# A change to a kernel

A Trainium2 kernel in raw Bass. Each change is traced through the code before it is run; then its result is given, and at the end why.

## The inputs

From the reference program:

~~~python
kernel_name = 'mk_adj_preln_d4_adj_r2_5a9217'
~~~

The reference program's inputs, by name, type and shape:

~~~text
x: float32 [2048, 128]
adj: float32 [2048, 2048]
L0_gnn_weight: float32 [128, 128]
L0_gnn_att_weight: float32 [4, 64]
L2_gnn_W: float32 [3, 128, 128]
L3_gnn_W: float32 [128, 128]
L3_gnn_a: float32 [1, 256]
~~~

## The kernel

This version passes the check below. Parts that the changes do not touch are left out, as marked.

~~~python
import math
import concourse.bass as bass
from concourse import mybir
from contextlib import ExitStack
F32 = mybir.dt.float32
F32R = mybir.dt.float32r
I32 = mybir.dt.int32
BF16 = mybir.dt.bfloat16
ALU = mybir.AluOpType
ACT = mybir.ActivationFunctionType
AX_X = mybir.AxisListType.X
P = 128
N = 2048
T = N // P
D = 128
H = 4
F = D // H
F1 = F + 1
HALF = N // 2
HT = T // 2
GT = 4
NG = T // GT
# ... lines 23 to 28 left out
CHUNKS = ((0, 6), (6, 13), (13, 16))
HP = P // 2
JW = CHUNKS[2][0]
NC = len(CHUNKS)
# ... lines 33 to 38 left out
def gnn_stack(nc, x, adj, w0, att0, w2, w3, a3, out):
    ctx = ExitStack()
    with ctx:
        def at(name, kb, shape, dt=F32):
            return nc.alloc_sbuf_tensor_at(name, shape, dt, offset=int((kb + LOW) * KB))
        def sem(name):
            return ctx.enter_context(nc.semaphore(name))
        A = at("A", 0, [P, T, N], BF16)
        ATr = at("ATr", 0, [P, T, HALF], F32R)
        AT = at("AT", 64, [P, T, N], BF16)
# ... lines 49 to 51 left out
        B = 144.5
# ... lines 53 to 71 left out
        O = at("O", B + 57, [P, T, H, F1])
        pmcol, p2col, c2col = (at(name, B + 65.5 + 0.25 * k, [P, H, T]) for k, name in enumerate(("pmcol", "p2col", "c2col")))
        Oc = at("Oc", 136, [P, T, H, F1])
        slots = at("slots", B + 48, [P, T, T])
# ... lines 76 to 85 stand in the diff
        some = at("some", B + 54.75, [P, T, T], BF16)
        whp = at("whp", B + 55.25, [P, T, 3, WC], BF16)
        Os = at("Os", B + 29, [P, T, H, F1])
        accs = [at(f"accs_{b}", B + 15.375 + 6.03125 * b, [P, GT, PC]) for b in range(2)]
# ... lines 90 to 121 left out
        denc = [at(f"denc_{b}", 24 * b, [P, NC - 1, N]) for b in range(2)]
        denw = [at(f"denw_{b}", 24 * b + 16, [P, HALF]) for b in range(2)]
        qBw = at("qBw", 199, [P, HALF])
# ... lines 125 to 131 stand in the diff
        t3 = e3[:, :, 2]
        cr2 = at("cr2", 203.375, [P, T, 2])
        q3 = at("q3", 203.5, [P, T])
        um3 = at("um3", 203.5625, [P, T])
        rp = at("rp", 203.625, [P, T, 2, 3], BF16)
        last3 = at("last3", 203.8125, [P, NC, 2])
        rest2 = at("rest2", 203.84375, [P, T, 2])
        ATc3 = [at(f"ATc3_{b}", 196 + 1.5 * b, [P, NC, P]) for b in range(2)]
        tc = [at(f"tc_{b}", 136 + 2 * b, [P, BANK]) for b in range(2)]
        top = [(LOW + 212.5) * KB]
        def const(name, shape, dt=F32):
            size = 1
            for n in shape[1:]:
                size *= n
            size = -(-size * (2 if dt == BF16 else 4) // 32) * 32
            t = nc.alloc_sbuf_tensor_at(name, shape, dt, offset=int(top[0]))
            top[0] += size
            return t
        ident = const("ident", [P, P])
        identb = const("identb", [P, P], BF16)
        ones = const("ones", [P, P])
        zeros = const("zeros", [P, P], BF16)
        onesb = const("onesb", [P, P], BF16)
        slotb = const("slotb", [P, T, T], BF16)
        iota = const("iota", [P, P], BF16)
# ... lines 157 to 162 stand in the diff
        dense = const("dense", [P, 1], I32)
        W3 = const("W3", [P, D + 2])
        a3B = const("a3B", [P, 2, D])
        W2 = const("W2", [P, 3, D])
# ... lines 167 to 175 left out
        tcol = const("tcol", [P, T, H])
# ... lines 177 to 190 left out
        bank = [ctx.enter_context(nc.psum_tensor(f"bank{i}", [P, BANK], F32)) for i in range(8)]
# ... lines 192 to 205 left out
        proj_banks = sem("proj_banks")
        proj_ready = sem("proj_ready")
# ... lines 208 to 225 left out
        choice = sem("choice")
        g_ready = sem("g_ready")
        gathered = sem("gathered")
        w_copied = sem("w_copied")
        e_copied = sem("e_copied")
        exp0_ready = sem("exp0_ready")
        tau_bank = sem("tau_bank")
# ... lines 233 to 247 stand in the diff
        exp3_ready = sem("exp3_ready")
        qt_ready = sem("qt_ready")
# ... lines 250 to 252 left out
        t_ready = sem("t_ready")
        own3_ready = sem("own3_ready")
        yd_ready = sem("yd_ready")
        att3_ready = sem("att3_ready")
        att3_used = sem("att3_used")
        un3_kept = sem("un3_kept")
# ... lines 259 to 272 left out
        mm_bank = sem("mm_bank")
# ... lines 274 to 276 left out
        acc_used = sem("acc_used")
# ... lines 278 to 297 left out
        x_final = sem("x_final")
        passed = sem("passed")
# ... lines 300 to 306 stand in the diff
        def choose(engine, layer, by_slots, over_all):
            first = layer == 0
            engine.wait_ge(choice, 2 if first else 3)
            flag = engine.alloc_register(f"dense_{layer}_" + str(engine.engine).split(".")[-1])
            engine.reg_load(flag, (dense if first else dense3)[0:1, 0:1])
            with engine.If_ne(flag, 0):
                over_all()
            with engine.Else():
                by_slots()
# ... lines 316 to 323 left out
        def within(it, ahead):
            return not isinstance(it, int) or 0 <= it + ahead < T
# ... lines 326 to 337 left out
        def steps(engine, lead, follow, turn=None):
# ... lines 339 to 354 left out
        def _(sp):
            sp.dma_start(X[:, :, :], x.rearrange("(t p) f -> p t f", p=P)).then_inc(x_loaded, 16)
            def load(it, b):
                sp.dma_start(a32[b][:, :], adj[bass.ds(it * P, P), :]).then_inc(a_loaded[b], 16)
            for b in range(4):
                load(b, b)
            with sp.Fori(1, NG) as g:
                for b in range(4):
                    sp.wait_ge(a_ready, 4 * g + b - 3)
                    load(4 * g + b, b)
            sp.wait_ge(tau_turned, 1)
            sp.dma_start(tau[:, :], tauT[:, :]).then_inc(tau_stored, 16)
            sp.wait_ge(tau_stored, 16)
            def by_slots():
                for it in range(T):
                    if it >= 2:
# ... lines 371 to 377 stand in the diff
                sp.wait_ge(x_final, q + 1)
                sp.dma_start(outT[:, ts, :], X[:, ts, :]).then_inc(stored, 16)
            sp.wait_ge(stored, 16 * NG)
        @block.gpsimd
        def _(pool):
            for free, count in CREDIT.items():
                pool.sem_inc(free, count)
# ... lines 385 to 387 left out
            nc.gpsimd.memset(WH[:, :, :, F:F1], 1.0).then_inc(const_ready, 1)
# ... lines 389 to 394 left out
            nc.gpsimd.tensor_copy(identb[:, :], ident[:, :]).then_inc(const_ready, 1)
# ... lines 396 to 434 left out
            def over_all():
# ... lines 436 to 439 left out
                with pool.Fori(0, 2) as g:
                    for e in range(2):
                        h = 2 * g + e
                        pool.wait_ge(oT_ready, 4 * g + 2 * e + 2)
                        nc.gpsimd.tensor_copy(whc[e][:, :, :], WH[:, :, bass.ds(h, 1), :].rearrange("p t o f -> p t (o f)")).then_inc(cur_ready, 1)
                        nc.gpsimd.tensor_copy(cc[e][:, :], c1col[:, bass.ds(h, 1), :].rearrange("p o t -> p (o t)")).then_inc(cur_ready, 1)
                        nc.gpsimd.tensor_copy(cc2[e][:, :], c2col[:, bass.ds(h, 1), :].rearrange("p o t -> p (o t)")).then_inc(cur_ready, 1)
                        for half in range(2):
                            for k in range(4):
                                col = (pmcol, p2col)[k // 2]
                                t0 = HT * half + 4 * (k % 2)
                                diagonal(diag[k % 2], col[:, bass.ds(h, 1), t0:t0 + 4].rearrange("p o t -> p (o t)"),
# ... lines 452 to 458 stand in the diff
                pool.wait_ge(var_ready, NG * layer + q + 1)
                nc.gpsimd.tensor_tensor(rstd[:, ts], var[:, ts], power[:, ts], ALU.pow).then_inc(rstd_ready, 1)
            def even_tile(t, done):
                pool.wait_ge(mm_bank, done)
                nc.gpsimd.tensor_copy(Ar[t % 4][:, :, :], AT[:, :, t * P:t * P + P]).then_inc(ar_even, 1)
# ... lines 464 to 471 left out
            def t_diagonal(q):
                pool.wait_ge(exp3_ready, q + 1)
                diagonal(diag3[q % 2], t3[:, slice(GT * q, GT * q + GT)], 48 + q)
            rstd_group(3, NG - 1)
            for q in range(NG):
                t_diagonal(q)
# ... lines 478 to 483 stand in the diff
                for k in range(8):
                    diagonal(diag3[k % 2], (c3, r3)[k // 4][:, 4 * (k % 4):4 * (k % 4) + 4], n0 + k)
                pool.wait_ge(bc_bank, n0 + 8)
                pool.wait_ge(bc_copied, n0 + 8)
                def z_step(jt, s=None):
                    for q in range(2):
# ... lines 490 to 493 left out
                        nc.gpsimd.tensor_tensor(zb[q][:, :, :],
                                                cB3[:, bass.ds(jt * P, P)].unsqueeze(1).to_broadcast([P, HT, P]),
                                                r3[:, HT * q:HT * q + HT].unsqueeze(2).to_broadcast([P, HT, P]),
                                                ALU.add).then_inc(z_ready, 1)
                def lo_step(s, jt, b):
                    for q in range(2):
                        pool.wait_ge(den_ready, 2 * s + q + 1)
                        qs = slice(HT * q, HT * q + HT)
                        nc.gpsimd.tensor_tensor(den_lo[b][:, qs, :], zb[q][:, :, :], den_hi[b][:, qs, :].bitcast(F32),
                                                ALU.subtract).then_inc(lo_ready, 1)
# ... lines 504 to 515 left out
            def by_slots3():
                pool.wait_ge(num3_bank, 4 * (T - 1) + 8)
# ... lines 518 to 521 left out
        def _(act):
# ... lines 523 to 559 left out
            def over_all():
                act.wait_ge(tau_stored, 16)
                for n in range(16):
                    act.wait_ge(bc_bank, n + 1)
                    nc.scalar.copy(cB[n // 4][:, (n % 4) * BANK:(n % 4 + 1) * BANK], bank[4 + n % 2][:, :]).then_inc(bc_copied, 1)
                with act.Fori(0, 2) as g:
                    for e in range(2):
                        for half in range(2):
                            u = 4 * g + 2 * e + half
                            for k in range(4):
# ... lines 570 to 572 left out
                                nc.scalar.copy((pmB, p2B)[k // 2][:, lo:lo + BANK], bank[4 + k % 2][:, :]).then_inc(bc_copied, 1)
# ... lines 574 to 582 left out
                            nc.scalar.copy(oT[half][:, 0:BANK], bank[2 * half][0:F1, :])
                            nc.scalar.copy(oT[half][:, BANK:HALF], bank[2 * half + 1][0:F1, :]).then_inc(oT_ready, 1)
            def slot_copies(it, b):
                act.wait_ge(gathered, it + 3)
# ... lines 587 to 592 stand in the diff
                act.wait_ge(pc_used, it + 5)
                if not isinstance(it, int):
                    apart(act)
                nc.scalar.copy(Oc[:, bass.ds(it, 1), :, :].rearrange("p o h f -> p (o h f)"),
                               bank[7][:, 0:H * F1]).then_inc(oc_copied, 1)
            def previous_output(it, b):
                if not isinstance(it, int) or it > 0:
                    copy_output(it - 1)
# ... lines 601 to 606 stand in the diff
                for q in range(NG):
                    act.wait_ge(acc_used, NG * number + q + 1)
                    with act.Fori(0, GT // 2) as g:
                        for b in range(2):
                            act.wait_ge(mm_bank, T * number + GT * q + 2 * g + b + 1)
# ... lines 612 to 621 left out
            def odd_tile(t, done):
                act.wait_ge(mm_bank, done)
                nc.scalar.copy(Ar[t % 4][:, :, :], AT[:, :, t * P:t * P + P]).then_inc(ar_odd, 1)
            def wide_products(dst, number, turned=None, projected=None):
                for t in (1, 3):
                    odd_tile(t, T * number + (0 if number != 2 else t - 3))
                for q in range(NG):
                    act.wait_ge(acc_used, NG * number + q + 1)
# ... lines 630 to 654 left out
            def projected3(q):
# ... lines 656 to 660 left out
                nc.scalar.activation(q3[:, ts].unsqueeze(2), XW[:, ts, D:D + 1], ACT.Exp, scale=0.99).then_inc(q3_ready, 1)
# ... lines 662 to 676 left out
            for q in range(NG):
                act.wait_ge(bc_bank, 48 + q + 1)
                nc.scalar.copy(tB3[:, q * BANK:q * BANK + BANK], bank[6 - 4 * (q % 2)][:, :]).then_inc(bc_copied, 1)
            def broadcast_copies(n0):
                act.wait_ge(bc_copied, n0)
                for k in range(8):
                    act.wait_ge(bc_bank, n0 + k + 1)
# ... lines 684 to 689 stand in the diff
                    for q in range(2):
                        z = zb[q][:, :, :]
# ... lines 692 to 694 left out
                        nc.scalar.copy(den_hi[b][:, HT * q:HT * q + HT, :], z).then_inc(den_ready, 1)
                def dT_step(s, jt, b, half):
# ... lines 697 to 704 left out
                    nc.scalar.copy(xwc[b][:, :], XW[:, bass.ds(jt, 1), 0:D].rearrange("p o f -> p (o f)")).then_inc(xw_cur, 1)
                steps(act, den_step, dT_step)
                for q in range(4):
                    act.wait_ge(u_bank, q + 1)
                    nc.scalar.copy(uT[:, q * BANK:(q + 1) * BANK], bank[4 + q][:, :]).then_inc(uT_ready, 1)
                for q in range(4):
                    act.wait_ge(u_turned, q + 1)
                    nc.scalar.copy(Un[:, 4 * q:4 * q + 4, :].rearrange("p t f -> p (t f)"), bank[q][:, :]).then_inc(un_ready, 1)
            def inverse(it, b, c):
                n = 4 * it + c
                act.wait_ge(num3_bank, n + 9)
                act.wait_ge(att3_used, n + 1)
# ... lines 717 to 726 stand in the diff
                    apart(act)
                nc.scalar.activation(Un[:, bass.ds(it, 1), :].rearrange("p o f -> p (o f)"), bank[6 + b][:, 0:D], ACT.Copy,
                                     scale=um3[:, bass.ds(it, 1)]).then_inc(un3_kept, 1)
            def tile3(it, b):
                for c in range(4):
# ... lines 732 to 743 stand in the diff
            choose(act, 3, by_slots3, over_all3)
            wide_products(accs3, 3)
        @block.tensor
        def _(pe):
# ... lines 748 to 838 left out
            def over_all():
                for n in range(16):
                    broadcast(diag, n, n % 2)
                with pe.Fori(0, 2) as g:
                    for e in range(2):
                        for half in range(2):
# ... lines 845 to 858 left out
                            for t in range(HT):
                                last = nc.tensor.matmul(bank[6 + half][:, F1 * t:F1 * t + F1], oT[half][:, P * t:P * t + P],
# ... lines 861 to 867 stand in the diff
                    for jt in range(first, end):
                        for k in range(3):
                            nc.tensor.matmul(bank[b % 2][:, WC * c:WC * c + WC], G[b % 2][:, jt, :], whp[:, jt, k, :],
                                             start=jt == first and k == 0, stop=jt == end - 1 and k == 2)
# ... lines 872 to 877 left out
            def slot_output(it, b):
# ... lines 879 to 882 left out
                for h in range(H):
                    for c in range(NC):
                        last = nc.tensor.matmul(bank[7][:, F1 * h:F1 * h + F1], zc[b][:, c, h, :],
                                                wc[b][:, c, F1 * h:F1 * h + F1], start=c == 0, stop=c == NC - 1)
# ... lines 887 to 892 stand in the diff
            choose(pe, 0, by_slots, over_all)
            def product(adjacency, pieces, number, columns, turn=None, project=None):
                pe.wait_ge(pieces_ready, NG * number + NG)
                for q in range(NG):
                    with pe.Fori(0, GT // 2) as g:
                        for b in range(2):
# ... lines 899 to 903 left out
                            last.then_inc(mm_bank, 1)
# ... lines 905 to 974 left out
            def over_all3():
# ... lines 976 to 1009 left out
                for t in range(T):
                    pe.wait_ge(uT_ready, t // 4 + 1)
                    last = nc.tensor.transpose(bank[t // 4][:, P * (t % 4):P * (t % 4) + P], uT[:, P * t:P * t + P],
                                               ident[:, :])
# ... lines 1014 to 1037 stand in the diff
                        j0 = P * (4 * c + k)
                        for part in range(NC - 1):
                            nc.tensor.matmul(bank[c][:, P * k:P * k + P], denc[b][:, part, j0:j0 + P],
                                             ATc3[b][:, part, :], start=k == 0 and part == 0, stop=False,
                                             skip_group_check=True)
                for k in range(4):
                    j0 = BANK * p + P * k
                    for c in (2 * p, 2 * p + 1):
                        rows = slice(HP * (c % 2), HP * (c % 2) + HP)
                        last = nc.tensor.matmul(bank[c][:, P * k:P * k + P], denw[b][rows, j0:j0 + P],
                                                ATc3[b][rows, NC - 1, :], start=False, stop=k == 3, skip_group_check=True)
                        if k == 3:
                            last.then_inc(num3_bank, 1)
            def u3(it, b, c):
                pe.wait_ge(att3_ready, 4 * it + c + 9)
                if c == 0:
                    pe.wait_ge(un3_kept, it + 1)
# ... lines 1055 to 1057 left out
                last.then_inc(att3_used, 1)
            def tile3(it, b):
                for p in range(2):
                    num3(it, b, p)
                    if within(it, -1):
                        u3(it - 1, 1 - b, 2 * p)
                        u3(it - 1, 1 - b, 2 * p + 1)
# ... lines 1065 to 1071 stand in the diff
                t_row(3)
                pe.wait_ge(bc_copied, 52)
                sweep(pe, tile3)
                for c in range(4):
                    u3(T - 1, 1, c)
# ... lines 1077 to 1079 left out
        def _(dve):
# ... lines 1081 to 1085 left out
            def counted(by_slots, over_all):
                before, after = done[0], []
                def run(part):
# ... lines 1089 to 1091 left out
                    if done[0] < after[0]:
                        dve.sem_inc(vec, after[0] - done[0])
# ... lines 1094 to 1210 left out
            dve.sem_inc(guard_ready, 1)
# ... lines 1212 to 1220 left out
            nc.vector.tensor_copy(iota[:, :], bank[5][:, 0:P]).then_inc(iota_ready, 1)
# ... lines 1222 to 1228 left out
            dve.sem_inc(over_ready, 1)
            nc.vector.tensor_copy(slotb[:, :, :], slots[:, :, :]).then_inc(choice, 1)
            dve.wait_ge(over_bank, 1)
            nc.vector.tensor_scalar(dense[:, :], bank[5][:, 0:1], 0.0, None, ALU.is_gt).then_inc(choice, 1)
            def finish(o):
                Ow, Osw = (t[:, :, :, :].rearrange("p t h f -> p t (h f)") for t in (o, Os))
# ... lines 1235 to 1240 stand in the diff
                then(nc.vector.reciprocal(tcol[:, :, :].unsqueeze(3), o[:, :, :, F:F1]))
                then(nc.vector.tensor_tensor(o[:, :, :, 0:F], o[:, :, :, 0:F],
                                             tcol[:, :, :].unsqueeze(3).to_broadcast([P, T, H, F]), ALU.mult))
                X4 = X[:, :, :].rearrange("p t (h f) -> p t h f", h=H)
                then(nc.vector.tensor_tensor(X4, X4, o[:, :, :, 0:F], ALU.add))
            def over_all():
# ... lines 1247 to 1260 left out
                nc.vector.tensor_scalar(p2col[:, :, :].rearrange("p h t -> p t h"), pcol[:, :, :], 0.2, None,
                                        ALU.mult).then_inc(guard_ready, 1)
                nc.vector.tensor_tensor(pmcol[:, :, :].rearrange("p h t -> p t h"), pcol[:, :, :], mcol[:, :, :],
                                        ALU.subtract).then_inc(guard_ready, 1)
                nc.vector.tensor_scalar(c2col[:, :, :], c1col[:, :, :], 0.2, None, ALU.mult).then_inc(guard_ready, 1)
                dve.wait_ge(guard_ready, 4)
                nc.vector.tensor_tensor(p2col[:, :, :].rearrange("p h t -> p t h"),
                                        p2col[:, :, :].rearrange("p h t -> p t h"), mcol[:, :, :],
                                        ALU.subtract).then_inc(guard_ready, 1)
                for grp in range(2):
                    dve.wait_ge(at_copied[grp], T + 2)
                with dve.Fori(0, 2) as g:
                    for e in range(2):
                        for half in range(2):
                            u = 4 * g + 2 * e + half
                            for jt in range(T):
# ... lines 1277 to 1285 left out
                                dve.sem_inc(uv_free, 1)
                            dve.wait_ge(o_turned, u + 3)
                            nc.vector.tensor_copy(O[:, HT * half:HT * half + HT, bass.ds(2 * g + e, 1), :].rearrange("p t o f -> p t (o f)"),
                                                  bank[6 + half][:, 0:HT * F1].rearrange("p (t f) -> p t f", f=F1)
                                                  ).then_inc(o_kept, 1)
                dve.wait_ge(o_kept, 8 + 2)
# ... lines 1292 to 1321 stand in the diff
            then(nc.vector.memset(pcs[:, :, 3 * D:PW], 1.0))
            for q in range(NG):
                dve.wait_ge(rstd_ready, NG + q + 1)
                nc.vector.scalar_tensor_tensor(var[:, group(q)].unsqueeze(2), mv[:, group(q), 0:1], -1.0,
                                               rstd[:, group(q)].unsqueeze(2), ALU.mult, ALU.mult).then_inc(shift_ready, 1)
                dve.sem_inc(h_ready, 1)
# ... lines 1328 to 1360 left out
            def layer2(q):
                dve.wait_ge(mm_copied, 2 * T + GT * q + GT + 2)
                join_wide(accs2, q, sg3)
                then(nc.vector.tensor_tensor(sg3[:, :, :], sg3[:, :, :], ys[:, group(q), 0:D], ALU.add))
# ... lines 1365 to 1390 stand in the diff
                part = 1.0 / (1 << HALVINGS)
                for k, f in enumerate((1.0, 0.01, -0.99)):
                    last = nc.vector.tensor_scalar(x3[:, ts, k:k + 1], XW[:, ts, D + 1:D + 2], f * part, None, ALU.mult)
                then(last)
            def exponentials(q0, q1):
# ... lines 1396 to 1403 left out
                dve.sem_inc(exp3_ready, q1 - q0)
# ... lines 1405 to 1414 left out
            nc.vector.tensor_scalar(c3s[:, :].unsqueeze(2), CR[:, :, 0:1], 0.01, None, ALU.mult).then_inc(logits_ready, 1)
            scaled(NG - 1, NG)
            dve.wait_ge(over_bank, 2)
            nc.vector.tensor_scalar(dense3[:, :], bank[7][:, 0:1], 0.0, None, ALU.is_gt).then_inc(choice, 1)
# ... lines 1419 to 1431 stand in the diff
                    for kt in tiles:
                        nc.vector.tensor_copy(ATr[:, kt, :], AT[:, kt, HALF * half:HALF * half + HALF]).then_inc(atr_ready, 1)
# ... lines 1434 to 1439 left out
                def rec_step(s, jt, b, half):
                    dve.wait_ge(att_free, s + 2)
                    for c in range(2):
# ... lines 1443 to 1447 left out
                        nc.vector.scalar_tensor_tensor(dT[c][:, :], bank[2 * b + c][:, :], 0.0, dT[c][:, :],
                                                       ALU.not_equal, ALU.mult).then_inc(num_free, 1)
# ... lines 1450 to 1456 left out
                dve.wait_ge(un_ready, 4)
                for q in range(NG - 1):
# ... lines 1459 to 1466 stand in the diff
                nc.vector.tensor_tensor(ul, last3[:, :, :].unsqueeze(3), pieces[:, :, :, 2:3], ALU.add).then_inc(rc_seq, 1)
                dve.wait_ge(rc_seq, 3 * it + 1)
                nc.vector.tensor_tensor(ul, ul, pieces[:, :, :, 1:2], ALU.add).then_inc(rc_seq, 1)
                dve.wait_ge(rc_seq, 3 * it + 2)
                nc.vector.tensor_tensor(ul, ul, pieces[:, :, :, 0:1], ALU.add).then_inc(rc_seq, 1)
                dve.wait_ge(rc_seq, 3 * it + 3)
                dve.sem_inc(e3_copied, 1)
            def den3(it, b, c):
                dve.wait_ge(rc_seq, 3 * it + 3)
                dve.wait_ge(num3_bank, 4 * it + 4)
                den, row = (denc[b][:, c, :], qB3) if c < NC - 1 else (denw[b][:, :], qBw)
                nc.vector.tensor_scalar(den, row[:, :], rc[b][:, c, 0:1], rc[b][:, c, 1:2],
                                        ALU.mult, ALU.max).then_inc(denc_ready, 1)
            def own3(it, b):
                if within(it, -2):
                    dve.wait_ge(att3_ready, 4 * it + 4)
                if not isinstance(it, int):
                    apart(dve)
                nc.vector.tensor_tensor(dTc[b][:, :, :],
                                        tB3[:, bass.ds(it * P, P)].unsqueeze(1).to_broadcast([P, T, P]),
                                        q3[:, :].unsqueeze(2).to_broadcast([P, T, P]), ALU.max).then_inc(own3_ready, 1)
            def times_y(it, b, c):
                n = 4 * it + c
                dve.wait_ge(y_ready, n + 1)
                dve.wait_ge(att3_ready, n + 7)
                nc.vector.tensor_tensor(tc[c % 2][:, :], bank[c][:, :], yc[b][c][:, :], ALU.mult).then_inc(t_ready, 1)
            def times_own(it, b, c):
# ... lines 1494 to 1496 left out
                nc.vector.tensor_tensor(own, own, yc[b][c][:, :], ALU.mult).then_inc(yd_ready, 1)
            def refine(it, b, c):
                n = 4 * it + c
                dve.wait_ge(yd_ready, n + 1)
                dve.wait_ge(t_ready, n + 5)
                nc.vector.scalar_tensor_tensor(yc[b][c][:, :], tc[c % 2][:, :], 2.0,
# ... lines 1503 to 1510 stand in the diff
                            den3(it + 1, 1 - b, c)
                        else:
# ... lines 1513 to 1519 left out
                    if not within(it, 1) and c < NG - 1:
                        if c == 0:
                            dve.wait_ge(un3_kept, GT * (NG - 1) + 2)
# ... lines 1523 to 1529 stand in the diff
                for c in range(NC):
                    den3(0, 0, c)
                dve.wait_ge(bc_copied, 52)
                own3(0, 0)
                edges3(1, 1)
                sweep(dve, tile3)
                dve.wait_ge(un3_kept, T + 2)
            choose(dve, 3, *counted(by_slots3, over_all3))
            split_wide(Un[:, group(NG - 1), :], pcs3, NG - 1)
            for q in range(NG):
                dve.wait_ge(mm_copied, 3 * T + GT * q + GT + 2)
                join_wide(accs3, q, s3)
                nc.vector.tensor_tensor(X[:, group(q), :], X[:, group(q), :], s3[:, :, :], ALU.add).then_inc(x_final, 1)
# ... lines 1543 to 1559 left out
~~~

## The check

Each version is built for the chip and then run in the instruction-level simulator with its race detector on. The run must end, and the outputs must be finite and agree with the reference within bounds. A version can fail by a data race, a semaphore race, a deadlock, NaN or inf, wrong values, a read of memory that it has not written, or a refusal by the build. The simulator fills memory that was never written with NaN and refuses most reads of bytes that still belong to an earlier tile.

## Change 1, to the kernel above

~~~diff
--- before.py
+++ after.py
@@ -76,10 +76,12 @@
         G = [at(f"G_{b}", B + 4 * b, [P, T, P], BF16) for b in range(2)]
         zc = [at(f"zc_{b}", B + 8 + 6 * b, [P, NC, H, P]) for b in range(4)]
         wc = [at(f"wc_{b}", B + 32 + 1.75 * b, [P, NC, WC]) for b in range(4)]
-        ATc = [at(f"ATc_{b}", B + 39 + 0.75 * b, [P, NC, P], BF16) for b in range(2)]
+        ATc = [at(f"ATc_{b}", B + 39 + 1.5 * b, [P, NC, P]) for b in range(2)]
         rows = [at(f"rows_{b}", B + 44 + 2 * b, [P, H * P]) for b in range(2)]
         tauT = at("tauT", B + 42.5, [T * H, P])
         tau = nc.dram_tensor("tau", (T * H, P), F32).ap()
+        kept_G = nc.dram_tensor("kept_G", (T * P, T * P), BF16).ap()
+        kept_A = nc.dram_tensor("kept_A", (T * P, NC * P), F32).ap()
         rest0 = at("rest0", B + 52, [P, 4, WC])
         vcol = at("vcol", B + 42, [P, T, H])
         tri = at("tri", B + 54.25, [P, P], BF16)
@@ -125,7 +127,6 @@
         dTc = [at(f"dTc_{b}", 48 + 8 * b, [P, T, P]) for b in range(2)]
         G3 = [at(f"G3_{b}", 168 + 4 * b, [P, T, P], BF16) for b in range(2)]
         yc = [[at(f"yc_{b}{c}", 152 + 8 * b + 2 * c, [P, BANK]) for c in range(4)] for b in range(2)]
-        Eb = at("Eb", 176, [P, T, P], BF16)
         x3 = at("x3", 203, [P, T, 3])
         e3 = at("e3", 203.1875, [P, T, 3])
         ul3 = e3[:, :, 0:2]
@@ -157,6 +158,7 @@
         halfb = const("halfb", [P, 1], BF16)
         rc = [const(f"rc_{b}", [P, NC, 2]) for b in range(2)]
         mk = const("mk", [P, T])
+        lone = const("lone", [P, T])
         over3 = const("over3", [P, 1])
         dense3 = const("dense3", [P, 1], I32)
         over = const("over", [P, 1])
@@ -233,15 +235,20 @@
         tau_turned = sem("tau_turned")
         tau_stored = sem("tau_stored")
         rows_loaded = [sem(f"rows_loaded{b}") for b in range(2)]
+        g_kept = [sem(f"g_kept{b}") for b in range(2)]
+        a_kept = [sem(f"a_kept{b}") for b in range(2)]
+        lone_ready = sem("lone_ready")
+        lone_kept = sem("lone_kept")
+        zc_zero = sem("zc_zero")
+        g3_loaded = [sem(f"g3_loaded{b}") for b in range(2)]
+        a3_loaded = [sem(f"a3_loaded{b}") for b in range(2)]
         pc_ready = sem("pc_ready")
         pc_used = sem("pc_used")
         oc_copied = sem("oc_copied")
         rp_ready = sem("rp_ready")
-        g3_ready = sem("g3_ready")
         g3_used = sem("g3_used")
         rc_seq = sem("rc_seq")
         e3_copied = sem("e3_copied")
-        at3_ready = sem("at3_ready")
         denc_ready = sem("denc_ready")
         num3_bank = sem("num3_bank")
         q3_ready = sem("q3_ready")
@@ -300,7 +307,7 @@
         stored = sem("stored")
         CREDIT = {uv_free: 2, p_free: 2, oT_ready: 4, o_turned: 2, o_kept: 2, at_copied[0]: 2, at_copied[1]: 2, mm_copied: 2,
                   some_ready: 2, gathered: 2, w_copied: 2, e_copied: 2, pc_ready: 4,
-                  g3_used: 2, e3_copied: 2, at3_ready: 2, num3_bank: 8, acc_used: 2, t_ready: 4, att3_ready: 8, att3_used: 8, un3_kept: 2,
+                  g3_used: 2, e3_copied: 2, num3_bank: 8, acc_used: 2, t_ready: 4, att3_ready: 8, att3_used: 8, un3_kept: 2,
                   pc_used: 4, num_bank: 4, num_free: 4, att_ready: 2, att_free: 2}
         def apart(engine):
             engine.sem_inc(passed, 1)
@@ -371,7 +378,47 @@
                         sp.wait_ge(pc_ready, it + 3)
                     sp.dma_start(rows[it % 2][:, :], tau[H * it:H * it + H, :].rearrange("h p -> (h p)").partition_broadcast(P)
                                  ).then_inc(rows_loaded[it % 2], 16)
-            choose(sp, 0, by_slots, lambda: None)
+                    keep_one_hot(it)
+                    if it > 0:
+                        keep_adjacency(it - 1)
+                keep_adjacency(T - 1)
+                for b in range(2):
+                    sp.wait_ge(g_kept[b], 16 * HT)
+                    sp.wait_ge(a_kept[b], 16 * HT)
+                sp.wait_ge(lone_ready, 1)
+                sp.dma_start(kept_A.rearrange("(t p) c -> t p c", p=P)[:, P - 1, 0:P].rearrange("t i -> i t"), lone[:, :],
+                             allow_slow_non_contiguous=True).then_inc(lone_kept, 16)
+                sp.wait_ge(lone_kept, 16)
+                sp.wait_ge(acc_used, 2 * NG + 2)
+                fetch(0)
+                fetch(1)
+            def nothing_kept():
+                for b in range(2):
+                    sp.sem_inc(g3_loaded[b], 16)
+                    sp.sem_inc(a3_loaded[b], 16)
+            def keep_one_hot(it):
+                sp.wait_ge(g_ready, 2 * it + 2)
+                sp.dma_start(kept_G[P * it:P * it + P, :], G[it % 2][:, :, :].rearrange("p j s -> p (j s)")
+                             ).then_inc(g_kept[it % 2], 16)
+            def keep_adjacency(it):
+                sp.wait_ge(e_copied, it + 3)
+                sp.dma_start(kept_A[P * it:P * it + P, :], ATc[it % 2][:, :, :].rearrange("p c i -> p (c i)")
+                             ).then_inc(a_kept[it % 2], 16)
+            def fetch(it):
+                b = it % 2
+                if it >= 2:
+                    sp.wait_ge(g3_used, it + 1)
+                sp.dma_start(G3[b][:, :, :].rearrange("p j s -> p (j s)"), kept_G[P * it:P * it + P, :]
+                             ).then_inc(g3_loaded[b], 16)
+                if it >= 2:
+                    sp.wait_ge(num3_bank, 4 * it + 4)
+                sp.dma_start(ATc3[b][:, :, :].rearrange("p c i -> p (c i)"), kept_A[P * it:P * it + P, :]
+                             ).then_inc(a3_loaded[b], 16)
+            def by_slots3():
+                for it in range(2, T):
+                    fetch(it)
+            choose(sp, 0, by_slots, nothing_kept)
+            choose(sp, 3, by_slots3, lambda: None)
             outT = out.rearrange("(t p) f -> p t f", p=P)
             for q in range(NG):
                 ts = slice(GT * q, GT * q + GT)
@@ -452,7 +499,10 @@
                                          16 + 16 * g + 8 * e + 4 * half + k)
                 pool.wait_ge(bc_bank, 48)
             def by_slots():
+                for b in range(4):
+                    nc.gpsimd.memset(zc[b][0:HP, NC - 1, :, :], 0.0).then_inc(zc_zero, 1)
                 pool.sem_inc(diag_ready, 48)
+                pool.wait_ge(zc_zero, 4)
             choose(pool, 0, by_slots, over_all)
             def rstd_group(layer, q):
                 ts = slice(GT * q, GT * q + GT)
@@ -478,6 +528,9 @@
             def over_all3():
                 n0 = 52
                 pool.wait_ge(logits_ready, 2)
+                for b in range(2):
+                    pool.wait_ge(g3_loaded[b], 16)
+                    pool.wait_ge(a3_loaded[b], 16)
                 pool.wait_ge(qt_ready, NG)
                 pool.wait_ge(bc_bank, n0)
                 pool.wait_ge(bc_copied, n0)
@@ -587,6 +640,8 @@
                 act.wait_ge(pc_used, it + 1)
                 nc.scalar.copy(wc[b][:, :, :].rearrange("p c w -> p (c w)"), bank[b % 2][:, 0:NC * WC]).then_inc(w_copied, 1)
                 act.wait_ge(pc_ready, it + 3)
+                if within(it, -2):
+                    act.wait_ge(a_kept[b % 2], 8 * (it - b % 2))
                 nc.scalar.copy(ATc[b % 2][:, :, :].rearrange("p c i -> p (c i)"),
                                bank[2 + b % 2][:, 0:NC * P]).then_inc(e_copied, 1)
             def copy_output(it):
@@ -601,6 +656,9 @@
             def by_slots():
                 rounds(act, slot_copies, previous_output)
                 copy_output(T - 1)
+                for b in range(2):
+                    act.wait_ge(g_kept[b], 16 * HT)
+                    act.wait_ge(a_kept[b], 16 * HT)
                 act.sem_inc(bc_copied, 48)
             choose(act, 0, by_slots, over_all)
             def products(dst, number, columns, turned=None, projected=None):
@@ -684,6 +742,9 @@
                     nc.scalar.copy((cB3, rB3)[k // 4][:, (k % 4) * BANK:(k % 4 + 1) * BANK], bank[4 + k % 2][:, :]).then_inc(bc_copied, 1)
                 act.wait_ge(bc_copied, n0 + 8)
             def over_all3():
+                for b in range(2):
+                    act.wait_ge(g3_loaded[b], 16)
+                    act.wait_ge(a3_loaded[b], 16)
                 broadcast_copies(52)
                 def den_step(s, jt, b):
                     act.wait_ge(num_bank, 2 * s + 2)
@@ -717,10 +778,6 @@
                 nc.scalar.activation(yc[b][c][:, :], bank[c][:, :], ACT.Ln).then_inc(ln_ready, 1)
                 act.wait_ge(ln_ready, n + 1)
                 nc.scalar.activation(yc[b][c][:, :], yc[b][c][:, :], ACT.Exp, scale=-1.0).then_inc(y_ready, 1)
-            def edges3(it, b):
-                act.wait_ge(g3_used, it + 3)
-                act.wait_ge(num3_bank, 4 * it + 4)
-                nc.scalar.copy(ATc3[b][:, :, :].rearrange("p c i -> p (c i)"), bank[4 + b][:, 0:NC * P]).then_inc(at3_ready, 1)
             def keep3(it, b):
                 act.wait_ge(att3_used, 4 * it + 12)
                 if not isinstance(it, int):
@@ -732,12 +789,8 @@
                     inverse(it, b, c)
                 if within(it, -1):
                     keep3(it - 1, 1 - b)
-                if within(it, 2):
-                    edges3(it + 2, b)
             def by_slots3():
-                act.wait_ge(rp_ready, 10)
-                edges3(0, 0)
-                edges3(1, 1)
+                act.wait_ge(rp_ready, 8)
                 sweep(act, tile3)
                 keep3(T - 1, 1)
                 act.wait_ge(num3_bank, 4 * (T - 1) + 8)
@@ -861,7 +914,7 @@
                                                         ident[0:F1, 0:F1], start=True, stop=True)
                             last.then_inc(o_turned, 1)
             def gather(it, b):
-                pe.wait_ge(g_ready, it + 1)
+                pe.wait_ge(g_ready, 2 * it + 2)
                 pe.wait_ge(w_copied, it + 1)
                 pe.wait_ge(e_copied, it + 1)
                 for c, (first, end) in enumerate(CHUNKS):
@@ -887,6 +940,7 @@
                 last.then_inc(pc_used, 1)
             def by_slots():
                 pe.wait_ge(pieces0_ready, 25)
+                pe.wait_ge(zc_zero, 4)
                 gather(0, 0)
                 rounds(pe, prepare, slot_output)
                 pe.sem_inc(bc_bank, 48)
@@ -1014,24 +1068,17 @@
                     if t % 4 == 3:
                         last.then_inc(u_turned, 1)
             def gather3(it, b):
-                pe.wait_ge(g3_ready, 2 * it + 2)
+                pe.wait_ge(g3_loaded[b], 8 * (it - b) + 16)
                 pe.wait_ge(e3_copied, it + 1)
-                pe.wait_ge(at3_ready, it + 1)
                 for c, (first, end) in enumerate(CHUNKS):
                     for jt in range(first, end):
-                        nc.tensor.matmul(bank[4 + b][:, P * c:P * c + P], G3[b][:, jt, :],
-                                         AT[:, jt, bass.ds(it * P, P)], start=jt == first, stop=jt == end - 1 and c > 0)
-                    if c == 0:
-                        nc.tensor.matmul(bank[4 + b][:, 0:P], Eb[:, bass.ds(it, 1), :].rearrange("p o s -> p (o s)"),
-                                         identb[:, :], start=False, stop=True)
-                    for jt in range(first, end):
-                        last = nc.tensor.matmul(bank[4 + b][:, P * NC + 6 * c:P * NC + 6 * c + 6], G3[b][:, jt, :],
+                        last = nc.tensor.matmul(bank[4 + b][:, 6 * c:6 * c + 6], G3[b][:, jt, :],
                                                 rp[:, jt, :, :].rearrange("p w k -> p (w k)"),
                                                 start=jt == first, stop=jt == end - 1)
                 last.then_inc(g3_used, 1)
             def num3(it, b, p):
                 pe.wait_ge(denc_ready, 3 * it + 3)
-                pe.wait_ge(at3_ready, it + 3)
+                pe.wait_ge(a3_loaded[b], 8 * (it - b) + 16)
                 for c in (2 * p, 2 * p + 1):
                     pe.wait_ge(t_ready, 4 * it + c + 1)
                     for k in range(4):
@@ -1065,7 +1112,7 @@
                 if within(it, 2):
                     gather3(it + 2, b)
             def by_slots3():
-                pe.wait_ge(rp_ready, 10)
+                pe.wait_ge(rp_ready, 8)
                 gather3(0, 0)
                 t_row(2)
                 gather3(1, 1)
@@ -1235,6 +1282,7 @@
                 then(nc.vector.tensor_scalar(tcol[:, :, :].unsqueeze(3), o[:, :, :, F:F1], 0.0, None, ALU.is_equal))
                 then(nc.vector.tensor_scalar(mk[:, :], tcol[:, :, 0:1].rearrange("p t o -> p (t o)"), 1.0, None,
                                              ALU.subtract))
+                nc.vector.tensor_copy(lone[:, :], tcol[:, :, 0:1].rearrange("p t o -> p (t o)")).then_inc(lone_ready, 1)
                 then(nc.vector.tensor_tensor(Os[:, :, :, :], tcol[:, :, :].unsqueeze(3).to_broadcast([P, T, H, F1]),
                                              wsum[:, :, :].unsqueeze(1).to_broadcast([P, T, H, F1]), ALU.mult))
                 then(nc.vector.tensor_tensor(Ow, Ow, Osw, ALU.add))
@@ -1292,30 +1340,40 @@
                 finish(O)
             def one_hot(it, b):
                 dve.wait_ge(gathered, it + 1)
-                if not isinstance(it, int):
-                    apart(dve)
-                nc.vector.tensor_tensor(G[b % 2][:, :, :], iota[:, :].unsqueeze(1).to_broadcast([P, T, P]),
-                                        slotb[:, bass.ds(it, 1), :].rearrange("p o j -> p (o j)").unsqueeze(2)
-                                        .to_broadcast([P, T, P]), ALU.is_equal).then_inc(g_ready, 1)
+                if it >= 2:
+                    dve.wait_ge(g_kept[it % 2], 16 * (it // 2))
+                nc.vector.tensor_tensor(G[b % 2][:, 0:JW, :], iota[:, :].unsqueeze(1).to_broadcast([P, JW, P]),
+                                        slotb[:, it, 0:JW].unsqueeze(2).to_broadcast([P, JW, P]),
+                                        ALU.is_equal).then_inc(g_ready, 1)
+                nc.vector.tensor_tensor(G[b % 2][:, JW:T, :].rearrange("p j (h s) -> p j h s", h=2),
+                                        iota[:, HP:P].unsqueeze(1).unsqueeze(1).to_broadcast([P, T - JW, 2, HP]),
+                                        slotb[:, it, JW:T].unsqueeze(2).unsqueeze(3).to_broadcast([P, T - JW, 2, HP]),
+                                        ALU.is_equal).then_inc(g_ready, 1)
             def slot_weights(it, b):
                 dve.wait_ge(w_copied, it + 3)
                 dve.wait_ge(e_copied, it + 3)
                 dve.wait_ge(rows_loaded[it % 2], 16 * (it // 2) + 16)
                 dve.wait_ge(pc_used, it + 1)
                 for c in range(NC):
+                    ps = slice(0 if c < NC - 1 else HP, P)
                     for h in range(H):
                         last = nc.vector.scalar_tensor_tensor(
-                            zc[b][:, c, h, :], rows[b % 2][:, P * h:P * h + P],
-                            wc[b][:, c, H * F1 + h:H * F1 + h + 1], ATc[b % 2][:, c, :], ALU.max, ALU.mult)
+                            zc[b][ps, c, h, :], rows[b % 2][ps, P * h:P * h + P],
+                            wc[b][ps, c, H * F1 + h:H * F1 + h + 1], ATc[b % 2][ps, c, :], ALU.max, ALU.mult)
                 last.then_inc(pc_ready, 1)
             def by_slots():
-                one_hot(0, 0)
                 for it in range(T):
-                    if it + 1 < T:
+                    if 0 < it < T - 1:
                         one_hot(it + 1, (it + 1) % 4)
                     slot_weights(it, it % 4)
                 dve.wait_ge(oc_copied, T)
+                for b in range(2):
+                    dve.wait_ge(g_kept[b], 16 * HT)
+                    dve.wait_ge(a_kept[b], 16 * HT)
                 finish(Oc)
+            dve.wait_ge(choice, 1)
+            one_hot(0, 0)
+            one_hot(1, 1)
             choose(dve, 0, *counted(by_slots, over_all))
             for q in range(NG):
                 moments(q)
@@ -1365,26 +1423,9 @@
                 then(nc.vector.tensor_tensor(X[:, group(q), :], X[:, group(q), :], sg3[:, :, :], ALU.add))
                 moments(q)
                 normal_group(3, 2, q, h3)
-            def one_hot3(it, b):
-                dve.wait_ge(g3_used, it + 1)
-                if not isinstance(it, int):
-                    apart(dve)
-                nc.vector.tensor_tensor(G3[b][:, 0:JW, :], iota[:, :].unsqueeze(1).to_broadcast([P, JW, P]),
-                                        slotb[:, bass.ds(it, 1), 0:JW].rearrange("p o j -> p (o j)").unsqueeze(2)
-                                        .to_broadcast([P, JW, P]), ALU.is_equal).then_inc(g3_ready, 1)
-                if not isinstance(it, int):
-                    apart(dve)
-                nc.vector.tensor_tensor(G3[b][:, JW:T, :].rearrange("p j (h s) -> p j h s", h=2),
-                                        iota[:, HP:P].unsqueeze(1).unsqueeze(1).to_broadcast([P, T - JW, 2, HP]),
-                                        slotb[:, bass.ds(it, 1), JW:T].rearrange("p o j -> p (o j)").unsqueeze(2)
-                                        .unsqueeze(3).to_broadcast([P, T - JW, 2, HP]), ALU.is_equal).then_inc(g3_ready, 1)
-            one_hot3(0, 0)
-            one_hot3(1, 1)
-            nc.vector.memset(Eb[:, :, :], 0.0).then_inc(rp_ready, 1)
             nc.vector.tensor_copy(last3[:, :, 0:1], zeros[:, 0:NC].unsqueeze(2)).then_inc(rp_ready, 1)
             nc.vector.tensor_copy(last3[:, :, 1:2], ident[:, P - 1:P].to_broadcast([P, NC]).unsqueeze(2)).then_inc(rp_ready, 1)
-            dve.wait_ge(rp_ready, 3)
-            nc.vector.tensor_scalar(Eb[:, :, P - 1:P], mk[:, :].unsqueeze(2), 1.0, None, ALU.add).then_inc(rp_ready, 1)
+            dve.wait_ge(rp_ready, 2)
             def scaled(q0, q1):
                 dve.wait_ge(proj_ready, T + q1)
                 ts = slice(GT * q0, GT * q1)
@@ -1419,13 +1460,13 @@
             exponentials(NG - 1, NG)
             nc.vector.tensor_tensor(um3[:, :].unsqueeze(2), ul3[:, :, 0:1], mk[:, :].unsqueeze(2), ALU.mult).then_inc(rp_ready, 1)
             nc.vector.tensor_copy(rp[:, :, :, 0], ul3[:, :, :]).then_inc(rp_ready, 1)
+            dve.wait_ge(rp_ready, 4)
+            nc.vector.tensor_tensor(rest2[:, :, :], ul3[:, :, :], rp[:, :, :, 0], ALU.subtract).then_inc(rp_ready, 1)
+            dve.wait_ge(rp_ready, 5)
+            nc.vector.tensor_copy(rp[:, :, :, 1], rest2[:, :, :]).then_inc(rp_ready, 1)
             dve.wait_ge(rp_ready, 6)
-            nc.vector.tensor_tensor(rest2[:, :, :], ul3[:, :, :], rp[:, :, :, 0], ALU.subtract).then_inc(rp_ready, 1)
+            nc.vector.tensor_tensor(rest2[:, :, :], rest2[:, :, :], rp[:, :, :, 1], ALU.subtract).then_inc(rp_ready, 1)
             dve.wait_ge(rp_ready, 7)
-            nc.vector.tensor_copy(rp[:, :, :, 1], rest2[:, :, :]).then_inc(rp_ready, 1)
-            dve.wait_ge(rp_ready, 8)
-            nc.vector.tensor_tensor(rest2[:, :, :], rest2[:, :, :], rp[:, :, :, 1], ALU.subtract).then_inc(rp_ready, 1)
-            dve.wait_ge(rp_ready, 9)
             nc.vector.tensor_copy(rp[:, :, :, 2], rest2[:, :, :]).then_inc(rp_ready, 1)
             def over_all3():
                 def narrow(half, tiles):
@@ -1459,8 +1500,7 @@
                     split_wide(Un[:, group(q), :], pcs3, q)
             def edges3(it, b):
                 dve.wait_ge(g3_used, it + 3)
-                dve.wait_ge(at3_ready, it + 3)
-                pieces = bank[4 + b][:, NC * P:NC * P + 6 * NC].rearrange("p (c w k) -> p c w k", w=2, k=3)
+                pieces = bank[4 + b][:, 0:6 * NC].rearrange("p (c w k) -> p c w k", w=2, k=3)
                 ul = rc[b][:, :, :].unsqueeze(3)
                 if within(it, -2):
                     dve.wait_ge(denc_ready, 3 * it - 3)
@@ -1503,8 +1543,6 @@
                                                dTc[b][:, 4 * c:4 * c + 4, :].rearrange("p j i -> p (j i)"),
                                                ALU.subtract, ALU.mult).then_inc(att3_ready, 1)
             def tile3(it, b):
-                if within(it, 2):
-                    one_hot3(it + 2, b)
                 for c in range(4):
                     if within(it, 1):
                         if c < NC:
@@ -1523,7 +1561,7 @@
                         split_wide(Un[:, group(c), :], pcs3, c)
                 refine(it, b, 3)
             def by_slots3():
-                dve.wait_ge(rp_ready, 10)
+                dve.wait_ge(rp_ready, 8)
                 edges3(0, 0)
                 dve.wait_ge(q3_ready, NG)
                 dve.wait_ge(qt_ready, NG)
~~~

### Trace

1. The diff in order.
- `ATc_b` becomes F32 with a 1.5 KiB pitch. DRAM tensors `kept_G` and `kept_A` are added. `Eb` goes and const `lone` [P,T] comes.
- New semaphores: `g_kept`, `a_kept`, `lone_ready`, `lone_kept`, `zc_zero`, `g3_loaded`, `a3_loaded`. `g3_ready` and `at3_ready` go.
- SP stores G and ATc in layer 0, patches `lone` in, and fetches `G3` and `ATc3`.
- Pool zeroes `zc[b][0:HP, NC-1]` and waits for loads in `over_all3`.
- ACT waits on `a_kept`, drops `edges3`, and waits at the ends.
- PE: `g_ready` doubles, and `gather3` keeps only its 6-column products.
- DVE: `lone` copy, two-part `one_hot` hoisted before the choice, half-partition last chunk, `one_hot3` removed, `rp_ready` renumbered.

2. Space for ATc. NC*P*4 = 1536 B = 1.5 KiB. The two sit at B+39..40.5 and B+40.5..42. `vcol` starts at B+42, `tauT` at B+42.5, and the four `wc` slots of 1.75 end at B+32+7 = B+39. They touch without overlapping. `lone` adds 64 B to the consts; LOW and several consts are left out, so no total can be formed.

3. Is G overwritten while its store or gather still runs? `gathered` has credit 2. `one_hot(2)` waits `gathered` >= 3, so gather 0 is done, and `g_kept[0]` >= 16*(2//2) = 16. For it=9: `gathered` >= 10 means gathers 0..7, and `g_kept[1]` >= 64 means stores 1,3,5,7. For it=15: `g_kept[1]` >= 112, seven stores (1..13). Each store's full count precedes the next store of that parity, so no two transfers in flight share a semaphore.

4. Is every one-hot made? Tiles 0 and 1 come before the choice. The loop with `0 < it < T - 1` makes tiles 2..15. That is 16 tiles and 32 increments; `gather(15)` needs 32. The store of tile `it` waits `2 * it + 2`.

5. ATc store against reuse. `keep_adjacency(it)` waits `e_copied` >= it+3; with credit 2 that is copy `it` complete. ACT at it=2 waits `a_kept[0]` >= 8*2 = 16; at it=9, 8*(9-1) = 64, four stores (1,3,5,7); at it=15, 112, seven stores. If the left-out `rounds` makes `it` symbolic for tiles 0 or 1, the value is 0 and the wait passes. The last store needs `e_copied` 18 = 2+16, which is reached.

6. Can SP's new waits close a cycle? SP in trip `it`: rows(it), which needs slot weights it-2; store G(it); store A(it-1). DVE in trip it: `one_hot(it+1)`, which needs G store it-1, then weights(it), which need rows(it). G store it-1 lies in SP trip it-1, behind rows(it-1), which needs weights it-3. ACT's copy(it) needs A store it-2, in SP trip it-1, behind G(it-1), which DVE made in trip it-2. All point backwards. SP then waits for `lone_ready` from `finish`; `finish` waits for stores already issued. `acc_used` >= 10 is reached by layer work that does not wait for SP. No cycle.

7. Last chunk in layer 0. G columns s and s+64 now both compare with `iota[HP:P]`, so gathered rows 0..63 duplicate rows 64..127. Do duplicates count twice? `ps = slice(HP, P)` writes only the upper half of zc; Pool zeroed the lower half of all four buffers and PE waits `zc_zero` >= 4. Zero times a finite duplicate in `wc` adds nothing. That this chunk's slots are 64 or above was already assumed by `one_hot3` with the same `slotb`. All operands start at partition 64, one quadrant, so the VectorE two-input rule raises nothing.

8. Does anything live under zc when Pool clears it? Pool has waited `choice` >= 2. Lines that place earlier buffers in B+8..B+32 are left out; no printed line shows a conflict. The same holds for the hoisted G writes at B..B+8, which now also run on the dense path beside Pool and ACT. There `cB`, `diag` and `whc` have left-out addresses, so this stays a risk and not a finding.

9. `lone`. `Eb[:, it, P-1]` was mk+1, with mk = tcol-1, hence tcol. Times the identity it put flag[i] at row 127, column i, chunk 0. The DMA writes `kept_A` row P*t+127, columns 0:P, from `lone[i, t]`: the same entry, overwritten instead of added. `last3` treats row 127 specially in every chunk, which fits a reserved slot; slot construction is left out. `lone` reads tcol before the later `reciprocal` on the same engine, with several `then` waits between. It follows all `a_kept` waits at 128 each, so the DRAM writes are ordered; `lone_kept` 16 precedes the fetches. The element-wise pattern carries `allow_slow_non_contiguous=True`.

10. Fetch early. `G3` is 168..176 = B+23.5..B+31.5, under `accs_1` (B+21.4..27.4) and `Os` (B+29..37.25). `Os` ends in layer 0. `acc_used` >= 10 less credit 2 is 8 joins: products 0 and 1. The wide product 2 uses `accs2`, whose address is left out. `ATc3` at 196..199 is B+51.5..54.5, over `rest0`, a layer 0 buffer by its place. Is anything of layer 2 there? No printed buffer shows it.

11. Steady state of layer 3. fetch(2): `g3_used` >= 3 less 2 is gather 0 done; `num3_bank` >= 12 less 8 is tile 0's four. fetch(9): `g3_used` 10 gives gathers 0..7; `num3_bank` 40-8 = 32 gives tiles 0..7. PE waits `8 * (it - b) + 16`: 16 for 0 and 1, 32 for 2, 80 for 9, 128 for 15. These are full multiples for each parity. Each prior load was waited for by the reader that frees the buffer.

12. Bank 4+b now holds columns 0..17 and only DVE reads it. `edges3` waits `g3_used` it+3, that gather; `gather3` waits `e3_copied` it+1, the edges of it-2. The removed `at3_ready` guarded ACT's read, which is gone. The DMA into ATc3 has its own wait in `num3`.

13. `rp_ready`: two last3 copies make 2, um3 3, rp 4, rest 5, copy 6, rest 7, copy 8. Waits 2, 4, 5, 6, 7 match, and the three final waits are 8. ACT's um3 read is covered by 8.

14. Branch mix. Layer 0 dense adds 16 to each load semaphore, enough for `over_all3`. Dense then sparse would read unwritten `G3`; whether `over3` includes `over` is left out. Sparse then dense: Pool and ACT wait for both loads first.

15. Weighing. Counts, parity, ranges and ordering all close. The riskiest new access is the early DMA into `G3` and `ATc3`, closed for the layer 1 accumulators by `sp.wait_ge(acc_used, 2 * NG + 2)`. Next are the hoisted one-hots and the zc clearing, over addresses not printed. The forecast is a pass, with a race over left-out neighbours as the alternative.

Verdict before the run: it passes the check (chance of passing: 73 in 100).

### Result

The version passed the check. It also gave the right result on a Trainium2 chip.

## Why change 1 passed

A near version failed with a data race:

~~~text
RaceCondition: Single-core race (core 0)
WRITE(ys_124) without proper synchronization with prior op READ(G_1_92) that updates g_kept1 to 128, but this WRITE only waited on g_kept1 >= 112. The prior op is SDMA packets on HWDGE queue of SP (qSPDynamicHW) engines 0,1,2,3,4,5,6,7,8,9,10,11,12,13,14,15 (#63 on engine 0).
Prior Instruction I-395 :  SP DMACopy wait:S[g_ready]>=32 out=[dt.bfloat16@kept_G_set+3932160:[[2048, 128], [1, 2048]]] in=[dt.bfloat16@G_1_92_set:[[2048, 128], [1, 2048]]] queue=qSPDynamicHW mode=Copy oob_is_err=True cce_op=AluOpType.bypass single_packet=False ant_dge_precooked=True  update:S[g_kept1]+=16
[cut]
~~~

From that version to this one:

~~~diff
--- before.py
+++ after.py
@@ -390,5 +390,5 @@
                              allow_slow_non_contiguous=True).then_inc(lone_kept, 16)
                 sp.wait_ge(lone_kept, 16)
-                sp.wait_ge(mm_bank, 2 * T)
+                sp.wait_ge(acc_used, 2 * NG + 2)
                 fetch(0)
                 fetch(1)
@@ -657,4 +657,7 @@
                 rounds(act, slot_copies, previous_output)
                 copy_output(T - 1)
+                for b in range(2):
+                    act.wait_ge(g_kept[b], 16 * HT)
+                    act.wait_ge(a_kept[b], 16 * HT)
                 act.sem_inc(bc_copied, 48)
             choose(act, 0, by_slots, over_all)
@@ -1365,4 +1368,7 @@
                     slot_weights(it, it % 4)
                 dve.wait_ge(oc_copied, T)
+                for b in range(2):
+                    dve.wait_ge(g_kept[b], 16 * HT)
+                    dve.wait_ge(a_kept[b], 16 * HT)
                 finish(Oc)
             dve.wait_ge(choice, 1)
~~~

The easiest place to break is the reuse of `G` after layer 0. G now has a second reader, SP's asynchronous store to `kept_G`. The last `one_hot` for `G_1`, tile 15, waits `dve.wait_ge(g_kept[it % 2], 16 * (it // 2))`, which is 112: seven stores. The eighth, of tile 15 itself, brings `g_kept1` to 128, and PE's gather says nothing about it.

The near version's message gives exactly this: WRITE(ys_124) waited only for `g_kept1 >= 112`, against the READ of `G_1_92` that updates it to 128. The address of `ys` is not printed; the message shows that the two share bytes. Which engine writes `ys` is not named.

Here DVE waits before `finish(Oc)` with `dve.wait_ge(g_kept[b], 16 * HT)` and the same for `a_kept`, and ACT waits likewise before `act.sem_inc(bc_copied, 48)`. 16 * 8 = 128 covers all stores of a parity. The deciding rule is the DMA page's: only the full completion count says that a transfer is done. The message applies it to a source still being read. Inside the loop, each G rewrite waits for all earlier stores of its parity. Whether either engine's waits alone would suffice was not run. The third difference, SP's wait before `fetch(0)`, moved from `mm_bank` to `acc_used`; the message does not concern it.

The trace in hindsight. The forecast was right. Steps 3, 5 and 11 decided it: full multiples of 16 per parity order each reuse of `G` and `ATc` inside the loop after their stores, and the readers of `G3` and `ATc3` after their loads. The trace is incomplete at the place that mattered: step 3 stops at tile 15's wait of 112 and does not ask who waits for the eighth store, and step 6 mentions the waits before `finish` only as a possible cycle. Step 15 names the fetch as the riskiest access instead. Steps 2, 8, 10 and 14 left doubts on unprinted lines; the pass settles that space suffices and that no race was found on the path that ran. Whether dense then sparse can occur stays open.

To carry over. When a change adds a DMA store out of a reused SBUF buffer, check the writers that reuse its bytes after the loop as well as the next trip: the loop's waits need not cover the last store, and a wait for its full count before those writers, here 128 and not 112, does.
